# A change to a kernel

A Trainium2 kernel in raw Bass. Each change is traced through the code before it is run; then its result is given, and at the end why.

## The inputs

From the reference program:

~~~python
kernel_name = 'mk_audio_tower_d1_tok_audfeat256_r4_8f0d27'
~~~

The reference program's inputs, by name, type and shape:

~~~text
x: float32 [64, 1, 10240]
L0_tok_conv0_w: float32 [128, 1, 10]
L0_tok_conv0_b: float32 [128]
L0_tok_conv1_w: float32 [128, 128, 8]
L0_tok_conv1_b: float32 [128]
L0_tok_conv2_w: float32 [128, 128, 4]
L0_tok_conv2_b: float32 [128]
L0_tok_conv3_w: float32 [128, 128, 4]
L0_tok_conv3_b: float32 [128]
L0_tok_n0_w: float32 [128]
L0_tok_n0_b: float32 [128]
L0_tok_n1_w: float32 [128]
L0_tok_n1_b: float32 [128]
L0_tok_n2_w: float32 [128]
L0_tok_n2_b: float32 [128]
L0_tok_n3_w: float32 [128]
L0_tok_n3_b: float32 [128]
L0_tok_n4_w: float32 [128]
L0_tok_n4_b: float32 [128]
L0_tok_mlp_w1: float32 [128, 512]
L0_tok_mlp_b1: float32 [512]
L0_tok_mlp_w2: float32 [512, 512]
L0_tok_mlp_b2: float32 [512]
L0_tok_mlp_w3: float32 [512, 1]
L0_tok_mlp_b3: float32 [1]
L0_attn_Q: float32 [8, 32, 64]
L0_attn_K: float32 [8, 32, 64]
L0_attn_VO: float32 [8, 64, 64]
L0_ffn_hl_w: float32 [4, 16, 64]
L0_ffn_hl_b: float32 [4, 16]
L0_ffn_wq: float32 [4, 4, 16, 16]
L0_ffn_wk: float32 [4, 16, 16]
L0_ffn_wv: float32 [4, 16, 16]
L0_ffn_gate_w: float32 [4, 4, 64]
L0_ffn_gate_b: float32 [4, 4]
L0_ffn_ln_g: float32 [16]
L0_ffn_ln_b: float32 [16]
L0_ffn_fc1_w: float32 [16, 16]
L0_ffn_fc1_b: float32 [16]
L0_ffn_fc2_w: float32 [16, 16]
L0_ffn_fc2_b: float32 [16]
L0_ffn_fnorm_g: float32 [16]
L0_ffn_fnorm_b: float32 [16]
L0_ffn_fgate_w: float32 [4, 64]
~~~

## The kernel

This version passes the check below. Parts that the changes do not touch are left out, as marked.

~~~python
from contextlib import ExitStack
import numpy as np
import concourse.bass as bass
from concourse import mybir
F32 = mybir.dt.float32
BF16 = mybir.dt.bfloat16
F32R = mybir.dt.float32r
ALU = mybir.AluOpType
ACT = mybir.ActivationFunctionType
AX = mybir.AxisListType
P = 128
B = 64
C = 128
BANK = 512
# ... lines 15 to 19 left out
T = L3
TN = T // 2
DMLP = 512
G = 4
NGRP = B // G
WIN = K0 + 1
WROWS = 16
JW = P // WROWS
NQ = JW // 2
# ... lines 29 to 34 left out
def mark(eng, sem):
    eng.sem_inc(sem, 1)
# ... lines 37 to 51 left out
LATER = (("ident", P, (P,)), ("upto", P, (P,)), ("before", P, (P,)), ("centre", P, (P,)), ("iota", P, (TN + 1,)),
# ... lines 53 to 57 left out
def size(entries):
    return sum(int(np.prod(shape)) for _, _, shape in entries)
class Weights:
    def __init__(self, area, sem):
        self.place = {}
        for entries, at in ((MLP_KEPT, 0), (MLP_RAW, size(MLP_KEPT)), (LATER, size(MLP_KEPT))):
            for name, parts, shape in entries:
                n = int(np.prod(shape))
                v = area[0:parts, at:at + n]
                self.place[name] = v.rearrange("p (a b) -> p a b", b=shape[1]) if len(shape) == 2 else v
                at += n
# ... lines 69 to 71 left out
    def load(self, eng, d, entries, signal):
        for name, _, _ in entries:
# ... lines 74 to 83 left out
def conv_phase(nc, sem, d, wts, feat, spare):
    with ExitStack() as ph:
        def tmp(name, shape, dt=F32):
            return ph.enter_context(nc.sbuf_tensor("cv_" + name, shape, dt))
        HI, LO = 0, 1
        PASSES = ((HI, HI), (HI, LO), (LO, HI))
# ... lines 90 to 97 left out
        rows = tmp("rows", [P, NX * JW, WROWS])
        w0 = tmp("w0", [P, C])
        n0bw = tmp("n0bw", [P, C])
        w0f = tmp("w0f", [P, 2, C])
        w0s = tmp("w0s", [P, 2, 2, C], F32R)
        w0T = tmp("w0T", [C, P])
        n0w = tmp("n0w", [P, C])
        wmask = tmp("wmask", [P, P])
        rowsel = tmp("rowsel", [P, JW])
# ... lines 107 to 114 stand in the diff
        taps = {"c1": K1, "c2": K2, "c3": K3}
        w = feat[:, 0:(K1 + K2 + K3) * C].rearrange("p (k c) -> p k c", c=C)
        ws = tmp("ws", [P, 2, K1 + K2 + K3, C], F32R)
        first_tap = {"c1": 0, "c2": K1, "c3": K1 + K2}
        wmean = tmp("wmean", [P, 1 + K1 + K2 + K3])
        cols = tmp("cols", [P, 9])
        bc = tmp("bc", [P, 3])
        h0 = [tmp(f"h0_{i}", [P, 2, R0, M], F32R) for i in range(2)]
        h1 = tmp("h1", [P, 2, G, R1_, M], F32R)
# ... lines 124 to 139 stand in the diff
        s_pprep = sem("s_pprep")
        s_a0 = sem("s_a0")
        s_hi0 = sem("s_hi0")
        s_a0free = sem("s_a0free")
        s_halo0 = sem("s_halo0")
        s_z, s_zused = sem("s_z"), sem("s_zused")
        s_v = sem("s_v")
        s_sdx, s_rcx = sem("s_sdx"), sem("s_rcx")
        s_rows, s_tr = sem("s_rows"), sem("s_tr")
# ... lines 149 to 156 stand in the diff
        TILES = [("c1", 0), ("c2", 1), ("c1", 1), ("c3", 0), ("c1", 2), ("c2", 0), ("c1", 3)]
        SLOTS = len(TILES)
        COL = {"c1": (3, 4), "c2": (5, 6), "c3": (7, 8)}
        BIAS = {"c1": 0, "c2": 1, "c3": 2}
        def slots(i):
            if isinstance(i, int) and i == NGRP:
                return [(0, "c2", 1), (1, "c3", 0)]
            return [(t, k, a) for t, (k, a) in enumerate(TILES)
                    if not (isinstance(i, int) and i == 0 and (k, a) in (("c2", 1), ("c3", 0)))]
        def n_of(i, t):
            if isinstance(i, int) and i == 0:
                return {0: 1, 2: 2, 4: 3, 5: 4, 6: 5}[t]
            if isinstance(i, int) and i == NGRP:
                return SLOTS * NGRP - 1 + t
            return i * SLOTS + (t - 1)
        def n12_of(i, t):
            if isinstance(i, int) and i == 0:
                return n_of(i, t)
            if isinstance(i, int) and i == NGRP:
                return (SLOTS - 1) * NGRP
            return i * (SLOTS - 1) + (t - (1 if t >= 3 else 0))
        def bank_of(i, u, t):
            if isinstance(i, int):
                return (n_of(i, t) - 1) % 2
            return (u + t) % 2
        def prev(i, t):
            at = [x[0] for x in slots(i)].index(t)
            if at > 0:
                return (i,) + slots(i)[at - 1]
            if isinstance(i, int) and i == 0:
                return None
            return (i - 1, SLOTS - 1) + TILES[-1]
        def set_at(i, t):
            if TILES[t][0] != "c1":
                return None
            s = TILES[t][1] + 1
            if s == G and isinstance(i, int) and i == NGRP - 1:
                return None
            return i * G + s, s % 2, s == G
        def first_after(i, t, at):
            return t == min(x[0] for x in slots(i) if x[0] >= at)
        def ahead(i):
            return not isinstance(i, int) or i + 2 < NGRP
        def iterations(eng, body):
            body(0, 0)
            body(1, 1)
            with eng.Fori(1, NGRP // 2 - 1) as pair:
                for u in range(2):
                    body(pair * 2 + u, u)
            body(NGRP - 2, 0)
            body(NGRP - 1, 1)
        def part_of(kind, part, which):
            if kind == "c1":
                return h1[:, which, part, PAD2:PAD2 + S2 * S3, :]
# ... lines 211 to 222 left out
        def _(sp):
            sp.dma_start(xw[0][:, :], d["x"][:, 0, :]).then_inc(s_x, 16)
            for t, n in ((w0, "w0"), (wmask, "wmask"), (ident, "ident"), (cols, "cols"), (n0bw, "n0bw"),
# ... lines 226 to 233 left out
            with sp.Fori(0, NGRP // 2 - 1) as pair:
                for u in range(2):
                    sp.wait_ge(s_split, pair * 2 + (u + 1))
                    mark(sp, s_spmark)
# ... lines 238 to 240 left out
        def _(pool):
            def edges0(m, buf):
                pool.wait_ge(s_a0free, (m + 1) * NQ)
                mark(pool, s_poolmark)
                h, e = h0[buf], R0 - PAD1
                pool.tensor_copy(h[:, :, 0:PAD1, 1:M], h[:, :, e - PAD1:e, 0:M - 1]).then_inc(s_halo0, 1)
                pool.tensor_copy(h[:, :, e:R0, 0:M - 1], h[:, :, PAD1:2 * PAD1, 1:M]).then_inc(s_halo0, 1)
                for to, at in ((0, 4), (1, 3)):
                    pool.tensor_copy(h[:, :, to, 0:1], h[:, :, at, 0:1]).then_inc(s_halo0, 1)
                for to, at in ((e, e - 2), (e + 1, e - 3)):
                    pool.tensor_copy(h[:, :, to, M - 1:M], h[:, :, at, M - 1:M]).then_inc(s_halo0, 1)
            def edges(i, t, kind, part):
                pool.wait_ge(s_lo, n12_of(i, t))
                mark(pool, s_poolmark)
                if kind == "c1":
                    v, e = h1[:, :, part, :, :].unsqueeze(2), R1_ - 1
                else:
                    v, e = h2[:, :, 2 * part:2 * part + 2, :, :], R2 - 1
# ... lines 259 to 262 left out
            def spread(g):
                pool.wait_ge(s_rcx, g + 1)
                if not isinstance(g, int) or g > 0:
                    pool.wait_ge(s_tr, g)
                mark(pool, s_poolmark)
                pool.tensor_copy(rows[:, :, 0:WROWS - 1], rcx[:, :].unsqueeze(2).broadcast_to((P, NX * JW, WROWS - 1))).then_inc(s_rows, 1)
            def split(g, u):
                pool.wait_ge(s_xn, g + 1)
                if not isinstance(g, int) or g >= 2:
                    pool.wait_ge(s_a0, (g - 1) * (G * NQ))
                mark(pool, s_poolmark)
                pool.tensor_copy(xs[u][:, HI, :], xw[u][:, :]).then_inc(s_xhi, 1)
# ... lines 275 to 299 stand in the diff
            pe.transpose(pa[:, 0, 0:P], w0[:, :], ident[:, :]).then_inc(s_pprep, 1)
            pe.wait_ge(s_prep, 4)
            pe.matmul(pa[:, 1, 0:P], w0T[:, :], w0T[:, :], start=True, stop=True).then_inc(s_pprep, 1)
            pe.matmul(pa[:, 2, 0:3], onesm[:, :], cols[:, 0:3], start=True, stop=True).then_inc(s_pprep, 1)
            def stat_z(g, u, sets):
                pe.wait_ge(s_x, (g + 1) * 16)
                if sets is not None:
                    pe.wait_ge(s_a0free, sets)
# ... lines 308 to 317 left out
            def stat_t(g, sets):
# ... lines 319 to 321 left out
                mark(pe, s_pemark)
                for x in range(NX):
                    m = pe.transpose(pa[:, x // NT, (x % NT) * P:(x % NT + 1) * P],
                                     rows[:, x * JW:(x + 1) * JW, :].rearrange("p j r -> p (j r)"), ident[:, :])
                m.then_inc(s_tr, 1)
            def conv0(m, gp, s):
                x = xs[gp][:, :, s * CH0:(s + 1) * CH0]
                if not isinstance(m, int) or m > 0:
                    pe.wait_ge(s_a0free, m * NQ)
                for j in range(2):
                    for k, (a, b) in enumerate(PASSES):
                        for q in range(NQ):
                            rows_q = slice(q * 2 * WROWS, (q + 1) * 2 * WROWS)
                            mm = pe.matmul(pa[:, q, :].rearrange("p (b j m) -> p j b m", b=2, m=M)[:, j, :, :], w0s[rows_q, a, j, :],
                                           x[rows_q, b, :].rearrange("p (b m) -> p b m", m=M), start=(k == 0), stop=(k == 2))
                            if (j, k) == (1, 2):
# ... lines 338 to 354 stand in the diff
                if kind == "c1":
                    pe.wait_ge(s_halo0, (i * G + (part + 1)) * 6)
                    src = [h0[part % 2][:, :, k:k + S1 * (S2 * S3 - 1) + 1:S1, :] for k in range(K1)]
                elif kind == "c2":
                    pe.wait_ge(s_halo, (n12_of(i, 2) if part == 0 else n12_of(i - 1, 6)) * 4)
                    src = [h1[:, :, 2 * part:2 * part + 2, k:k + S2 * (S3 - 1) + 1:S2, :] for k in range(K2)]
                else:
                    pe.wait_ge(s_halo, ((SLOTS - 1) * NGRP if isinstance(i, int) and i == NGRP else n12_of(i, 1)) * 4)
                    src = [h2[:, :, :, k, :] for k in range(K3)]
                total = len(PASSES) * taps[kind]
# ... lines 365 to 377 stand in the diff
                    if s:
                        m, _, nxt = s
                        if nxt:
                            pe.wait_ge(s_split, i + 2)
                        if ahead(i) and part == 1:
                            pe.wait_ge(s_zused, i + 3)
                        if ahead(i) and part == 2:
                            pe.wait_ge(s_sdx, i + 3)
# ... lines 386 to 394 stand in the diff
                        stat_v(i + 2, (i * G + 3) * NQ)
                    if ahead(i) and (kind, part) == ("c1", 2):
                        stat_t(i + 2, (i * G + 4) * NQ)
            pe.wait_ge(s_prep, 5)
            for g in range(2):
                stat_z(g, g, None)
                stat_v(g, None)
                pe.wait_ge(s_sdx, g + 1)
                stat_t(g, None)
                pe.wait_ge(s_xn, g + 1)
            pe.wait_ge(s_w0prep, 4)
            pe.wait_ge(s_split, 1)
            conv0(0, 0, 0)
# ... lines 408 to 421 stand in the diff
                act.wait_ge(s_v, g + 1)
# ... lines 423 to 442 stand in the diff
                act.wait_ge(s_yn, n)
                act.activation(part_of(kind, part, HI), shaped(kind, yn[b][:, :]), ACT.Relu,
                               bias=cols[:, COL[kind][1]:COL[kind][1] + 1]).then_inc(s_relu, 1)
            def body(i, u):
                for t, kind, part in slots(i):
                    n, b = n_of(i, t), bank_of(i, u, t)
                    before = prev(i, t)
# ... lines 450 to 458 stand in the diff
                    if before and kind != "c1":
                        relu(*before, n - 1, 1 - b)
            act.wait_ge(s_w0, 8 * 16)
            act.wait_ge(s_prep, 1)
            deviation_x(0)
            deviation_x(1)
            take0(0, 0)
# ... lines 466 to 475 stand in the diff
            def prep(ins, sem=s_prep):
# ... lines 477 to 484 stand in the diff
            prep(dve.tensor_reduce(wmean[:, 0:1], w0[:, :], AX.X, ALU.add))
            prep(dve.tensor_scalar(wmean[:, 0:1], wmean[:, 0:1], 1.0 / C, None, ALU.mult))
            prep(dve.tensor_scalar(w0[:, :], w0[:, :], wmean[:, 0:1], None, ALU.subtract))
            dve.wait_ge(s_pprep, 1)
            prep(dve.tensor_copy(w0T[:, :], pa[:, 0, 0:P]))
            dve.wait_ge(s_pprep, 3)
            dve.tensor_tensor(gram[:, :], pa[:, 1, 0:P], wmask[:, :], ALU.mult)
            dve.tensor_scalar(selv[:, :], rowsel[:, :], 1.0 / (C - 1), None, ALU.mult)
            dve.tensor_tensor(bc[:, :], cols[:, 0:3], pa[:, 2, 0:3], ALU.subtract)
            prep(dve.tensor_tensor(w0[:, :], w0[:, :], n0w[:, :], ALU.mult))
            def products(g, u):
# ... lines 496 to 498 left out
                dve.tensor_tensor(prod[:, :].rearrange("p (a n) -> p a n", a=2), pa[:, 0:2, :],
                                  xw[u][:, :].rearrange("p (a n) -> p a n", a=2), ALU.mult).then_inc(s_zused, 1)
            def inverse_x(g):
                dve.wait_ge(s_sdx, g + 1)
                if not isinstance(g, int) or g > 0:
                    dve.wait_ge(s_rows, g)
                dve.reciprocal(rcx[:, :], sdx[:, :]).then_inc(s_rcx, 1)
            def normalise_x(g, u):
# ... lines 507 to 544 stand in the diff
                                  ALU.subtract).then_inc(s_lo, 1)
            def windows(i, u, t):
                if ahead(i) and first_after(i, t, 1):
                    products(i + 2, u)
                if ahead(i) and first_after(i, t, 3):
                    inverse_x(i + 2)
                if ahead(i) and t == 5:
                    normalise_x(i + 2, u)
            def body(i, u):
                for t, kind, part in slots(i):
# ... lines 555 to 569 stand in the diff
            inverse_x(0)
            prep(dve.tensor_tensor(w0[:, :], w0[:, :], n0bw[:, :], ALU.add), s_w0prep)
            prep(dve.tensor_tensor(w0f[:, :, :], w0[:, :].unsqueeze(1).broadcast_to((P, 2, C)),
                                   parity[:, :].unsqueeze(2).broadcast_to((P, 2, C)), ALU.mult), s_w0prep)
            prep(dve.tensor_copy(w0s[:, HI, :, :], w0f[:, :, :]), s_w0prep)
            prep(dve.tensor_tensor(w0s[:, LO, :, :], w0f[:, :, :], w0s[:, HI, :, :].bitcast(F32), ALU.subtract), s_w0prep)
            normalise_x(0, 0)
            products(1, 1)
            inverse_x(1)
            normalise_x(1, 1)
            dve.wait_ge(s_wts, 3 * 16)
            m = wmean[:, 1:]
            prep(dve.tensor_reduce(m, w[:, :, :], AX.X, ALU.add), s_wprep)
            prep(dve.tensor_scalar(m, m, 1.0 / C, None, ALU.mult), s_wprep)
            prep(dve.tensor_tensor(w[:, :, :], w[:, :, :], m.unsqueeze(2).broadcast_to((P, K1 + K2 + K3, C)), ALU.subtract), s_wprep)
            dve.tensor_copy(ws[:, HI, :, :], w[:, :, :]).then_inc(s_whi, 1)
            dve.wait_ge(s_whi, 1)
            prep(dve.tensor_tensor(ws[:, LO, :, :], w[:, :, :], ws[:, HI, :, :].bitcast(F32), ALU.subtract), s_wprep)
            take0(0, 0)
# ... lines 589 to 599 stand in the diff
    HI, LO = 0, 1
    PASSES = ((HI, HI), (HI, LO), (LO, HI))
    DM = DMLP
    KT = DM // P
    NT = B * T // BANK
    BT = BANK // T
    with ExitStack() as ph:
        def tmp(name, shape, dt=F32):
            return ph.enter_context(nc.sbuf_tensor("ml_" + name, shape, dt))
# ... lines 609 to 616 left out
        ones = tmp("ones", [P, 1])
        p1 = ph.enter_context(nc.psum_tensor("ml_p1", [P, 2, BANK], F32))
        p2 = ph.enter_context(nc.psum_tensor("ml_p2", [P, KT, BANK], F32))
        p3 = ph.enter_context(nc.psum_tensor("ml_p3", [P, B], F32))
# ... lines 621 to 629 left out
        def _(sp):
# ... lines 631 to 633 left out
        def _(pe):
            wts.wait_mlp(pe)
            pe.wait_ge(s_ws, 2)
            def body(it, r, has):
                c = it * 2 + r
                if has(0):
                    for m in range(KT):
# ... lines 641 to 643 left out
                        for i, (a, b) in enumerate(PASSES):
                            m1 = pe.matmul(p1[:, m % 2, :], w1s[:, a, m * P:(m + 1) * P], fs[r % 2][:, b, :], start=(i == 0), stop=(i == 2))
                        m1.then_inc(s_m1, 1)
                if has(2):
                    pe.wait_ge(s_acc, (c - 1) * KT)
                    for q in range(BT):
                        col = (c - 2) * BT + q
                        out = p3[:, col:col + 1] if isinstance(col, int) else p3[:, bass.ds(col, 1)]
                        m3 = pe.matmul(out, acc[r % 2][:, q * T:(q + 1) * T], ones[:, :], start=True, stop=True)
# ... lines 653 to 664 left out
        def _(act):
            wts.wait_mlp(act)
            def body(it, r, has):
                c = it * 2 + r
                for m in range(KT):
                    if has(0):
                        act.wait_ge(s_m1, c * KT + (m + 1))
                        ge(act, s_zs, (c - 1) * KT + (m + 1))
                        act.activation(z1[:, m, :], p1[:, m % 2, :], ACT.Gelu, bias=b12[:, 0, m:m + 1]).then_inc(s_g1, 1)
                for m in range(KT):
                    if has(1):
# ... lines 676 to 678 left out
                        act.activation(z2[1 - r % 2][:, m, :], p2[:, m, :], ACT.Gelu, bias=b12[:, 1, m:m + 1]).then_inc(s_g2, 1)
            steps(act, NT, 2, 2, body)
            act.wait_ge(s_m3, NT)
            act.activation(imp[:, :], p3[:, :], ACT.Sigmoid, bias=b3[:, 0:1]).then_inc(s_sig, 1)
        @block.vector
        def _(dve):
# ... lines 685 to 691 left out
            def body(it, r, has):
# ... lines 693 to 699 left out
                for m in range(KT):
                    if has(2):
                        dve.wait_ge(s_g2, (c - 2) * KT + (m + 1))
                        if m == 0:
                            ge(dve, s_m3, c - 3)
                            dve.tensor_scalar(acc[r % 2][:, :], z2[r % 2][:, m, :], w3[:, m:m + 1], None, ALU.mult).then_inc(s_acc, 1)
                        else:
                            dve.wait_ge(s_acc, (c - 2) * KT + m)
                            dve.scalar_tensor_tensor(acc[r % 2][:, :], z2[r % 2][:, m, :], w3[:, m:m + 1], acc[r % 2][:, :],
                                                     ALU.mult, ALU.add).then_inc(s_acc, 1)
# ... lines 710 to 718 left out
def pool_phase(nc, sem, wts, feat, imp, tok):
    NB = BANK // TN
    NT = B // NB
    with ExitStack() as ph:
        def tmp(name, shape, dt=F32):
            return ph.enter_context(nc.sbuf_tensor("po_" + name, shape, dt))
        ident, upto, before, centre, iota, gb = (wts[n] for n in ("ident", "upto", "before", "centre", "iota", "n4"))
        one = tmp("one", [P, P])
        epsc = tmp("epsc", [P, 1])
# ... lines 728 to 731 left out
        XB = BANK // P
        vcol = tmp("vcol", [P, 1])
        sd, rc = tmp("sd", [P, XB]), tmp("rc", [P, XB])
        diag = tmp("diag", [P, XB, P])
        fin = [tmp(f"fin{i}", [P, NB * T]) for i in range(2)]
        fT = [tmp(f"fT{i}", [P, NB * T]) for i in range(2)]
        pooled, cen, sq, yn = ([tmp(f"{n}{i}", [P, BANK]) for i in range(2)] for n in ("pooled", "cen", "sq", "yn"))
        pt = ph.enter_context(nc.psum_tensor("po_pt", [P, NB * T], F32))
        pp = ph.enter_context(nc.psum_tensor("po_pp", [P, BANK], F32))
        py = ph.enter_context(nc.psum_tensor("po_py", [P, 2, BANK], F32))
        pv = ph.enter_context(nc.psum_tensor("po_pv", [P, XB], F32))
        pr = ph.enter_context(nc.psum_tensor("po_pr", [P, BANK], F32))
        s_imp, s_sum = sem("po_imp"), sem("po_sum")
        s_fin, s_t, s_fT = sem("po_fin"), sem("po_t"), sem("po_fT")
        s_pool, s_pooled, s_cen, s_sq = sem("po_pool"), sem("po_pooled"), sem("po_cen"), sem("po_sq")
        s_var, s_dev, s_rec, s_norm, s_relu = (sem("po_" + n) for n in ("var", "dev", "rec", "norm", "relu"))
        s_cev = sem("po_cev")
        s_x, s_share, s_wm, s_diag, s_sp = (sem("po_" + n) for n in ("x", "share", "wm", "diag", "sp"))
        block = ph.enter_context(nc.Block())
        @block.gpsimd
        def _(pool):
            wts.wait(pool)
            pool.wait_ge(s_rec, 1)
            for j in range(NT):
                if j >= 2:
                    pool.wait_ge(s_pool, j - 1)
                for a in range(2):
                    ge(pool, s_wm, j)
                    pool.tensor_tensor(share[a][:, :, :], cs[:, a, j * NB:(j + 1) * NB].unsqueeze(2).broadcast_to((P, NB, TN)),
                                       iota[:, 0:TN].unsqueeze(1).broadcast_to((P, NB, TN)), ALU.subtract).then_inc(s_x, 1)
# ... lines 762 to 769 left out
        def _(pe):
            wts.wait(pe)
            pe.wait_ge(s_imp, 1)
            pe.matmul(pr[:, 0:B], one[:, :], imp[:, :], start=True, stop=True).then_inc(s_sum, 1)
            pe.wait_ge(s_imp, 3)
            pe.matmul(pp[:, 0:B], upto[:, :], imp[:, :], start=True, stop=True)
            pe.matmul(pp[:, B:2 * B], before[:, :], imp[:, :], start=True, stop=True).then_inc(s_sum, 1)
            def body(it, r, has):
                j = it * 2 + r
                if has(4):
                    pe.wait_ge(s_diag, j - 3)
                    ge(pe, s_norm, j - 4)
                    pe.matmul(pr[:, :], one[:, :], diag[:, :, :].rearrange("p x c -> p (x c)"), start=True, stop=True).then_inc(s_sp, 1)
                if has(3):
# ... lines 784 to 787 left out
                    m.then_inc(s_var, 1)
# ... lines 789 to 808 left out
        def _(act):
            wts.wait(act)
            def body(it, r, has):
# ... lines 812 to 817 left out
                if has(3):
                    act.wait_ge(s_var, j - 2)
                    ge(act, s_diag, j - 3)
                    act.activation(sd[:, :], pv[:, :], ACT.Sqrt, bias=epsc[:, 0:1]).then_inc(s_dev, 1)
# ... lines 822 to 827 left out
                if has(2):
                    act.wait_ge(s_cen, j - 1)
                    ge(act, s_var, j - 3)
                    act.activation(sq[r][:, :], py[:, r, :], ACT.Square).then_inc(s_sq, 1)
# ... lines 832 to 834 left out
        def _(dve):
# ... lines 836 to 840 left out
            dve.reciprocal(rsum[:, :], pr[:, 0:B]).then_inc(s_imp, 1)
            dve.wait_ge(s_imp, 2)
            dve.scalar_tensor_tensor(imp[:, :], imp[:, :], float(TN), rsum[:, :], ALU.mult, ALU.mult).then_inc(s_imp, 1)
# ... lines 844 to 847 left out
            def body(it, r, has):
# ... lines 849 to 853 left out
                if has(4):
# ... lines 855 to 857 left out
                    dve.tensor_tensor(yn[r][:, :], cen[r][:, :], pr[:, :], ALU.mult).then_inc(s_norm, 1)
                if has(3):
                    dve.wait_ge(s_dev, j - 2)
                    dve.reciprocal(rc[:, :], sd[:, :]).then_inc(s_rec, 1)
                    dve.wait_ge(s_rec, j - 1)
                    ge(dve, s_sp, j - 3)
                    dve.tensor_tensor(diag[:, :, :], ident.unsqueeze(1).broadcast_to((P, XB, P)),
                                      rc[:, :].unsqueeze(2).broadcast_to((P, XB, P)), ALU.mult).then_inc(s_diag, 1)
# ... lines 866 to 874 left out
def layernorm(dve, act, s_v, s_a, count, x, out, work, stat, groups, width, eps):
# ... lines 876 to 878 left out
    def vector():
        dve.tensor_reduce(stat[:, 0, 0:groups], xv, AX.X, ALU.add).then_inc(s_v, 1)
        dve.wait_ge(s_v, count + 1)
        dve.tensor_scalar(stat[:, 0, 0:groups], stat[:, 0, 0:groups], 1.0 / width, None, ALU.mult).then_inc(s_v, 1)
# ... lines 883 to 887 left out
        dve.reciprocal(stat[:, 1, 0:groups], stat[:, 1, 0:groups]).then_inc(s_v, 1)
        dve.wait_ge(s_v, count + 5)
        return dve.tensor_tensor(ov, ov, bc(stat[:, 1, 0:groups]), ALU.mult)
    def scalar():
# ... lines 892 to 894 left out
        act.activation(stat[:, 1, 0:groups], stat[:, 1, 0:groups], ACT.Sqrt, bias=eps, scale=1.0 / width).then_inc(s_a, 1)
    return vector, scalar
D = TN
H1, R1 = 8, 32
NH, NE, DH = 4, 4, 16
def norm_phase(nc, sem, name, tok, xn):
    with ExitStack() as ph:
        work = ph.enter_context(nc.sbuf_tensor(name + "_work", [P, B, D], F32))
        stat = ph.enter_context(nc.sbuf_tensor(name + "_stat", [P, 2, B], F32))
        epsc = ph.enter_context(nc.sbuf_tensor(name + "_eps", [P, 1], F32))
# ... lines 905 to 908 left out
        def _(dve):
# ... lines 910 to 914 left out
        def _(act):
            a()
def attn_phase(nc, sem, wts, xn, tok):
    GB = BANK // P
    NG = B // GB
    HB = P // R1
# ... lines 921 to 923 left out
    with ExitStack() as ph:
        def tmp(name, shape, dt=F32):
            return ph.enter_context(nc.sbuf_tensor("at_" + name, shape, dt))
        def bank(name, shape):
            return ph.enter_context(nc.psum_tensor("at_" + name, shape, F32))
        ident, wqk, vo = wts["ident"], wts["wqk"], wts["vo"]
# ... lines 930 to 945 left out
        s_pemark, s_poolmark = sem("at_pemark"), sem("at_poolmark")
        s_s, s_max, s_sub, s_exp, s_t, s_ev = (sem("at_" + n) for n in ("s", "max", "sub", "exp", "t", "ev"))
        s_pv, s_rs, s_ctx, s_ct, s_cev, s_pr, s_add = (sem("at_" + n) for n in ("pv", "rs", "ctx", "ct", "cev", "pr", "add"))
        PIECES = {(0, 1): 0, (1, 0): 1, (1, 1): 2, (2, 1): 3, (3, 0): 4}
        block = ph.enter_context(nc.Block())
        def before(it, r, slot):
# ... lines 952 to 961 left out
        def _(pool):
# ... lines 963 to 968 left out
        def _(pe):
# ... lines 970 to 983 left out
            def body(it, r, has):
                j, g, b4, gp = it * 8 + r, it * 2 + r // GB, r % GB, r // GB
                cols = slice(b4 * P, b4 * P + P)
                for hg in range(HG):
# ... lines 988 to 999 left out
                    if hg == 0 and has(3):
                        pe.wait_ge(s_ctx, j - 2)
                        pe.wait_ge(s_qev, before(it, r, 0))
# ... lines 1003 to 1005 left out
                    if hg == 0 and has(2):
# ... lines 1007 to 1010 left out
                        for h in range(H1):
                            at = (h % HB) * (D + 1)
# ... lines 1013 to 1026 left out
        def _(act):
# ... lines 1028 to 1067 left out
        def _(dve):
            for i in range(2):
                dve.memset(kT[i][:, :, :, :], 0.0).then_inc(s_zero, 1)
            def body(it, r, has):
                j = it * 8 + r
                for hg in range(HG):
# ... lines 1074 to 1082 left out
                    if hg == 0 and has(2):
# ... lines 1084 to 1086 left out
                        dve.reciprocal(q, o[:, :, :, D:D + 1].rearrange("p h i e -> p h (i e)")).then_inc(s_rs, 1)
                        dve.wait_ge(s_rs, j - 1)
                        ge(dve, s_ct, j - 3)
                        dve.tensor_tensor(cx[r % 2][:, :, :].rearrange("p (h i) e -> p h i e", h=HG), o[:, :, :, 0:D],
                                          q.unsqueeze(3).broadcast_to((P, HG, HB, D)), ALU.mult).then_inc(s_ctx, 1)
# ... lines 1092 to 1097 left out
def mix_phase(nc, sem, wts, xn, sxs, fx):
# ... lines 1099 to 1106 left out
    with ExitStack() as ph:
        def tmp(name, shape, dt=F32):
            return ph.enter_context(nc.sbuf_tensor("mx_" + name, shape, dt))
        def bank(name, shape):
            return ph.enter_context(nc.psum_tensor("mx_" + name, shape, F32))
        ident, causal, hlw, hlbc, hlb = (wts[n] for n in ("ident", "causal", "hlw", "hlb_col", "hlb"))
# ... lines 1113 to 1136 left out
        resid, epsc, zero = tmp("resid", [P, D]), tmp("epsc", [P, 1]), tmp("zero", [P, 1])
# ... lines 1138 to 1143 left out
        s_prep, s_xs, s_q, s_qev = (sem("mx_" + n) for n in ("prep", "xs", "q", "qev"))
        s_s, s_max, s_sub, s_exp, s_t, s_ev = (sem("mx_" + n) for n in ("s", "max", "sub", "exp", "t", "ev"))
        s_sv, s_sx, s_svev, s_pv, s_rs, s_raw, s_om = (sem("mx_" + n) for n in ("sv", "sx", "svev", "pv", "rs", "raw", "om"))
        s_pemark, s_poolmark = sem("mx_pemark"), sem("mx_poolmark")
# ... lines 1148 to 1154 left out
        def before(it, r, slot):
# ... lines 1156 to 1167 left out
        def _(pool):
# ... lines 1169 to 1179 left out
        def _(pe):
# ... lines 1181 to 1199 left out
            def body(it, r, has):
                j, g, b4, gp = it * 8 + r, it * 2 + r // GB, r % GB, r // GB
                cols = slice(b4 * P, b4 * P + P)
                for e in range(NE):
# ... lines 1204 to 1218 left out
                    if e == 0 and has(2):
# ... lines 1220 to 1223 left out
                        for h in range(NH * NE):
                            at = h * (DH + 1)
# ... lines 1226 to 1228 left out
                    if e == 0 and has(0):
                        pe.wait_ge(s_qev, before(it, r, 0))
                        ge(pe, s_gev, j - 3)
                        pe.matmul(pM[:, 0:D], xT[gp][:, cols], hlw[:, :], start=True, stop=True)
                        pe.matmul(pM[:, D:2 * D], sxT[gp][:, cols], wv[:, :], start=True, stop=True).then_inc(s_sv, 1)
# ... lines 1234 to 1240 left out
                    if e == 1 and has(3):
# ... lines 1242 to 1244 left out
                        pe.wait_ge(s_qev, before(it, r, 1))
# ... lines 1246 to 1254 left out
        def _(act):
            wts.wait(act)
            def take(g, k, gp):
# ... lines 1258 to 1260 left out
                elif k == 1:
                    act.activation(sxT[gp][:, :], pM[0:D, :], ACT.Identity, bias=hlbc[:, 0:1]).then_inc(s_qev, 1)
# ... lines 1263 to 1278 left out
            def mixture(it, r, has, e):
                if not has(2 * GB + r % GB):
                    return
                at, g, gp = (r % GB, e), it * 2 + r // GB - 2, r // GB
# ... lines 1283 to 1288 left out
                if at == (3, 0):
                    act.wait_ge(s_c, g * LINKS + 12)
                    act.activation(istd[:, :], istd[:, :], ACT.Sqrt, bias=epsc[:, 0:1], scale=1.0 / DH).then_inc(s_std, 1)
# ... lines 1292 to 1311 left out
        def _(dve):
# ... lines 1313 to 1316 left out
            dve.tensor_copy(causalb[:, :, :], causal[:, :].unsqueeze(1).broadcast_to((P, NH, P))).then_inc(s_prep, 1)
            dve.memset(zero[:, :], 0.0).then_inc(s_prep, 1)
            dve.wait_ge(s_prep, 2)
            for i in range(2):
                for part in range(2):
                    dve.tensor_copy(kT[i][part][:, :, :].rearrange("p n t -> p (n t)"), zero[:, 0:1].broadcast_to((P, NH * BANK))).then_inc(s_zero, 1)
            dve.memset(epsc[:, :], 1e-8)
            def take(g, k, gp):
# ... lines 1325 to 1327 left out
                if k != KP:
                    dve.scalar_tensor_tensor(qT[gp][:, WHICH[k], :], qhi[:, :].bitcast(F32), lorow[:, 0:1], pM[:, :],
                                             ALU.mult, ALU.add).then_inc(s_qev, 1)
# ... lines 1331 to 1338 left out
            def mixture(it, r, has, e):
                if not has(2 * GB + r % GB):
                    return
                at, g, gp = (r % GB, e), it * 2 + r // GB - 2, r // GB
# ... lines 1343 to 1385 left out
            def body(it, r, has):
                j = it * 8 + r
                for e in range(NE):
# ... lines 1389 to 1396 left out
                    if e == 0 and has(2):
                        dve.wait_ge(s_pv, j - 1)
                        o = pO[:, 0:NH * NE * (DH + 1)].rearrange("p (h e) -> p h e", h=NH * NE)
                        dve.reciprocal(rs[:, :], o[:, :, DH:DH + 1].rearrange("p h e -> p (h e)")).then_inc(s_rs, 1)
                        dve.wait_ge(s_rs, j - 1)
                        dve.tensor_tensor(raw[:, :, :], o[:, :, 0:DH], rs[:, :].unsqueeze(2).broadcast_to((P, NH * NE, DH)), ALU.mult).then_inc(s_raw, 1)
                        dve.wait_ge(s_raw, j - 1)
                        ge(dve, s_gt, j - 9)
                        dve.tensor_tensor(om[(r - 2) // GB % 2][:, (r - 2) % GB, :].rearrange("p (n e d) -> p n e d", n=NH, e=NE), raw[:, :, :].rearrange("p (n e) d -> p n e d", n=NH),
                                          msk[r % 2][:, :, :].unsqueeze(2).broadcast_to((P, NH, NE, DH)), ALU.mult).then_inc(s_om, 1)
# ... lines 1407 to 1429 left out
def token_phase(nc, sem, name, wts, src, out, two, dram=None):
    GB = BANK // P
    NT = B // GB
    WO = D if two else NH
    with ExitStack() as ph:
        def tmp(n, shape):
            return ph.enter_context(nc.sbuf_tensor(name + n, shape, F32))
        def bank(n, shape):
            return ph.enter_context(nc.psum_tensor(name + n, shape, F32))
        ident, wa, ba, wb = wts["ident"], wts["fc1"], wts["fc1b"], wts["fc2" if two else "fgate"]
# ... lines 1440 to 1448 left out
        s_xs, s_t, s_fT, s_msk, s_h, s_hr, s_hT, s_y, s_out = (
            sem(name + n) for n in ("xs", "t", "fTs", "msks", "h", "hrs", "hTs", "y", "out"))
        block = ph.enter_context(nc.Block())
        s_pemark, s_poolmark = sem(name + "pemark"), sem(name + "poolmark")
# ... lines 1453 to 1457 left out
        if not two:
            @block.sync
            def _(sp):
# ... lines 1461 to 1464 left out
                sp.wait_ge(s_dma, 16 * NT)
        @block.gpsimd
        def _(pool):
            def body(it, r, has):
                j = it * 2 + r
                if has(0):
# ... lines 1471 to 1473 left out
                    part = src[:, v:v + GB, :] if isinstance(v, int) else src[:, bass.ds(v, GB), :]
                    pool.tensor_copy(xs[r][:, :].rearrange("p (b n) -> p b n", b=GB), part).then_inc(s_xs, 1)
            steps(pool, NT, DEEP, 2, body)
        @block.tensor
        def _(pe):
            wts.wait(pe)
            def body(it, r, has):
# ... lines 1481 to 1493 left out
                if has(LAG):
# ... lines 1495 to 1500 left out
                    m.then_inc(s_y, 1)
            steps(pe, NT, DEEP, 2, body)
        @block.scalar
        def _(act):
            wts.wait(act)
            def body(it, r, has):
# ... lines 1507 to 1515 left out
                if two and has(1):
                    act.wait_ge(s_h, j)
                    ge(act, s_hT, j - 2)
                    act.activation(hr[1 - r][:, :], pH[:, 1 - r, :], ACT.Relu, bias=ba[:, 0:1]).then_inc(s_hr, 1)
# ... lines 1520 to 1524 left out
        def _(dve):
            wts.wait(dve)
            def body(it, r, has):
# ... lines 1528 to 1532 left out
                if two and has(1):
# ... lines 1534 to 1536 left out
                    dve.tensor_tensor(hT[1 - r][:, :], hr[1 - r][:, :], msk[1 - r][:, :], ALU.mult).then_inc(s_hT, 1)
                def at(t, lag):
# ... lines 1539 to 1543 left out
                if two and has(2):
                    dve.wait_ge(s_y, j - 1)
# ... lines 1546 to 1548 left out
                    dve.tensor_tensor(h, pY[:, r, 0:GB * WO].rearrange("p (b n) -> p b n", b=GB),
                                      bb.unsqueeze(1).broadcast_to((P, GB, WO)), ALU.add).then_inc(s_out, 1)
# ... lines 1551 to 1557 left out
                if not two and has(1):
                    dve.wait_ge(s_y, j)
# ... lines 1560 to 1563 left out
                    dve.tensor_tensor(lg[1 - r][:, :, :], y, top[:, :].unsqueeze(2).broadcast_to((P, GB, NH)), ALU.subtract).then_inc(s_out, 1)
# ... lines 1565 to 1575 left out
def hidden_phase(nc, sem, wts, hx):
    GR = B * NH
    with ExitStack() as ph:
        def tmp(name, shape):
            return ph.enter_context(nc.sbuf_tensor("hi_" + name, shape, F32))
        epsc = tmp("eps", [P, 1])
# ... lines 1582 to 1589 left out
        def _(act):
# ... lines 1591 to 1594 left out
            act.activation(istd[:, :], istd[:, :], ACT.Sqrt, bias=epsc[:, 0:1], scale=1.0 / DH).then_inc(s_a, 1)
        @block.vector
        def _(dve):
            wts.wait(dve)
            dve.memset(epsc[:, :], 1e-8).then_inc(s_c, 1)
# ... lines 1600 to 1604 left out
            dve.reciprocal(istd[:, :], istd[:, :]).then_inc(s_c, 1)
            dve.wait_ge(s_c, 4)
            dve.tensor_tensor(hv, hv, istd[:, :].unsqueeze(2).broadcast_to((P, GR, DH)), ALU.mult).then_inc(s_c, 1)
# ... lines 1608 to 1612 left out
def ffn_all(nc, sem, wts, tok, out):
    with ExitStack() as ph:
        def buf(name, shape):
            return ph.enter_context(nc.sbuf_tensor("f_" + name, shape, F32))
# ... lines 1617 to 1650 left out
    tok = {k[len("L0_tok_"):]: v for k, v in a.items() if k.startswith("L0_tok_")}
# ... lines 1652 to 1709 left out
def audio_tower(nc, d, out):
    with ExitStack() as ctx:
        marks = {}
        def sem(name):
            for engine in ("pemark", "poolmark", "spmark"):
                if name.endswith(engine):
                    if engine not in marks:
                        marks[engine] = ctx.enter_context(nc.semaphore(engine))
                    return marks[engine]
            return ctx.enter_context(nc.semaphore(name))
        tok = ctx.enter_context(nc.sbuf_tensor("tok", [P, B, TN], F32))
# ... lines 1721 to 1746 left out
~~~

## The check

Each version is built for the chip and then run in the instruction-level simulator with its race detector on. The run must end, and the outputs must be finite and agree with the reference within bounds. A version can fail by a data race, a semaphore race, a deadlock, NaN or inf, wrong values, a read of memory that it has not written, or a refusal by the build. The simulator fills memory that was never written with NaN and refuses most reads of bytes that still belong to an earlier tile. The race detector takes semaphore waits and drains, with what follows from them, as order. Queue order serves between TensorE's matmuls and transposes, except in the row-tile case below; on another engine it does not order a compute instruction's write after an earlier compute instruction's read, whatever the distance. It also counts as data races, when nothing orders them, two engines on one PSUM bank and 32-partition quadrant, reads included; two matmuls from different row tiles of one tiling mode into one bank and quadrant; and two Pool instructions in which different Q7 cores both read or both write the same 16 partitions, the cores being counted from each operand's start partition. A wait on an engine's compute instruction covers its earlier compute instructions. Most reads of SBUF or PSUM bytes last written under another tensor's name are refused, padding included.

## Change 1, to the kernel above

~~~diff
--- before.py
+++ after.py
@@ -107,8 +107,7 @@
         parity = tmp("parity", [P, 2])
         gram = tmp("gram", [P, P])
         selv = tmp("selv", [P, JW])
-        vcol = tmp("vcol", [P, 1])
-        ones = tmp("ones", [P, P])
+        onesv = tmp("onesv", [P, P])
         onesm = tmp("onesm", [P, P])
         ident = tmp("ident", [P, P])
         epsc = tmp("epsc", [P, 1])
@@ -124,16 +123,11 @@
         h2 = tmp("h2", [P, 2, G, R2, M], F32R)
         y, sq, yn = ([spare[:, (2 * k + i) * BANK:(2 * k + i + 1) * BANK] for i in range(2)] for k in range(3))
         NT = BANK // P
-        sd = tmp("sd", [P, NT])
-        rc = tmp("rc", [P, NT])
-        rch = tmp("rch", [P, NT], F32R)
-        rcl = tmp("rcl", [P, NT])
-        diag = spare[:, 6 * BANK:7 * BANK].rearrange("p (x c) -> p x c", c=P)
+        mhalf = tmp("mhalf", [P, 1])
         act3 = spare[:, 7 * BANK:8 * BANK]
         pa = ph.enter_context(nc.psum_tensor("pa", [P, NQ, BANK], F32))
         pc = ph.enter_context(nc.psum_tensor("pc", [P, 2, BANK], F32))
-        pv = ph.enter_context(nc.psum_tensor("pv", [P, NT], F32))
-        pr = ph.enter_context(nc.psum_tensor("pr", [P, BANK], F32))
+        pv = ph.enter_context(nc.psum_tensor("pv", [P, 2, BANK], F32))
         s_w0, s_wts, s_x = sem("s_w0"), sem("s_wts"), sem("s_x")
         s_prep = sem("s_prep")
         s_w0prep, s_wprep, s_whi = sem("s_w0prep"), sem("s_wprep"), sem("s_whi")
@@ -149,8 +143,8 @@
         s_xn = sem("s_xn")
         s_split, s_xhi = sem("s_split"), sem("s_xhi")
         s_tile, s_y, s_sq, s_var = sem("s_tile"), sem("s_y"), sem("s_sq"), sem("s_var")
-        s_rch, s_rcl, s_ones = sem("s_rch"), sem("s_rcl"), sem("s_ones")
-        s_sd, s_rc, s_diag, s_bc, s_yn = sem("s_sd"), sem("s_rc"), sem("s_diag"), sem("s_bc"), sem("s_yn")
+        s_half = sem("s_half")
+        s_sd, s_rc, s_yn = sem("s_sd"), sem("s_rc"), sem("s_yn")
         s_relu, s_act, s_lo = sem("s_relu"), sem("s_act"), sem("s_lo")
         s_halo = sem("s_halo")
         s_poolmark, s_pemark, s_spmark = sem("s_poolmark"), sem("s_pemark"), sem("s_spmark")
@@ -275,25 +269,37 @@
                 pool.wait_ge(s_xhi, g + 1)
                 mark(pool, s_poolmark)
                 pool.tensor_tensor(xs[u][:, LO, :], xw[u][:, :], xs[u][:, HI, :].bitcast(F32), ALU.subtract).then_inc(s_split, 1)
+            def inverse(n, b):
+                pool.wait_ge(s_sd, n)
+                mark(pool, s_poolmark)
+                pool.tensor_tensor(sq[b][:, :], sq[b][:, :], mhalf[:, 0:1].broadcast_to((P, BANK)), ALU.pow).then_inc(s_rc, 1)
             def body(i, u):
                 for t, kind, part in slots(i):
+                    n, b = n_of(i, t), bank_of(i, u, t)
+                    before = prev(i, t)
+                    if before:
+                        inverse(n - 1, 1 - b)
                     if set_at(i, t):
                         edges0(set_at(i, t)[0], set_at(i, t)[1])
-                    before = prev(i, t)
+                    if ahead(i) and t == 6:
+                        split(i + 2, u)
                     if before and before[2] != "c3":
                         edges(*before)
                     if ahead(i) and first_after(i, t, 3):
                         spread(i + 2)
-                if ahead(i):
-                    split(i + 2, u)
+            pool.wait_ge(s_half, 1)
             pool.memset(rows[:, :, WROWS - 1:WROWS], 1.0)
             for g in range(2):
                 spread(g)
                 split(g, g)
             edges0(0, 0)
             iterations(pool, body)
+            n = n_of(NGRP, 0)
+            inverse(n - 1, n % 2)
             edges(*prev(NGRP, 0))
+            inverse(n, (n - 1) % 2)
             edges(*prev(NGRP, 1))
+            inverse(n + 1, n % 2)
         @block.tensor
         def _(pe):
             pe.wait_ge(s_prep, 3)
@@ -338,17 +344,10 @@
                                 mm.then_inc(s_a0, 1)
             def var(n, b):
                 pe.wait_ge(s_sq, n)
-                if not isinstance(n, int) or n > 1:
-                    pe.wait_ge(s_sd, n - 1)
-                for x in range(NT):
-                    m = pe.matmul(pv[:, x:x + 1], sq[b][:, x * P:(x + 1) * P], vcol[:, :], start=True, stop=True)
-                m.then_inc(s_var, 1)
-            def spread(n):
-                pe.wait_ge(s_diag, n)
-                if not isinstance(n, int) or n > 1:
-                    pe.wait_ge(s_yn, n - 1)
-                pe.matmul(pr[:, :], ones[:, :], diag[:, :, :].rearrange("p x c -> p (x c)"), start=True, stop=True).then_inc(s_bc, 1)
-            def tile(i, u, t, kind, part, var_at=None, spread_at=None):
+                if not isinstance(n, int) or n > 2:
+                    pe.wait_ge(s_sd, n - 2)
+                pe.matmul(pv[:, b, :], onesv[:, :], sq[b][:, :], start=True, stop=True).then_inc(s_var, 1)
+            def tile(i, u, t, kind, part, var_at):
                 n, b = n_of(i, t), bank_of(i, u, t)
                 if not isinstance(n, int) or n > 2:
                     pe.wait_ge(s_y, n - 2)
@@ -365,13 +364,9 @@
                 for at in range(total):
                     if at == var_at and prev(i, t):
                         var(n - 1, 1 - b)
-                    if at == spread_at and prev(i, t):
-                        spread(n - 1)
                     (a, c), k = PASSES[at // taps[kind]], at % taps[kind]
                     m = pe.matmul(pc[:, b, :], ws[:, a, first_tap[kind] + k, :], src[k][:, c], start=(at == 0), stop=(at == total - 1))
                 m.then_inc(s_tile, 1)
-                if spread_at == total:
-                    spread(n - 1)
             def body(i, u):
                 for t, kind, part in slots(i):
                     s = set_at(i, t)
@@ -386,9 +381,7 @@
                         if ahead(i) and part == 3:
                             pe.wait_ge(s_xn, i + 3)
                         conv0(m, 1 - u if nxt else u, 0 if nxt else part + 1)
-                    total = len(PASSES) * taps[kind]
-                    var_at, spread_at = (0, 13) if s else (5, 12)
-                    tile(i, u, t, kind, part, var_at, spread_at)
+                    tile(i, u, t, kind, part, 0 if s else 5)
                     if ahead(i) and (kind, part) == ("c1", 0):
                         stat_z(i + 2, u, (i * G + 2) * NQ)
                     if ahead(i) and (kind, part) == ("c1", 1):
@@ -408,14 +401,9 @@
             pe.wait_ge(s_wprep, 4)
             iterations(pe, body)
             n = n_of(NGRP, 0)
-            var(n - 1, n % 2)
-            spread(n - 1)
-            tile(NGRP, 0, 0, "c2", 1)
-            var(n, (n - 1) % 2)
-            spread(n)
-            tile(NGRP, 0, 1, "c3", 0)
+            tile(NGRP, 0, 0, "c2", 1, 0)
+            tile(NGRP, 0, 1, "c3", 0, 0)
             var(n + 1, n % 2)
-            spread(n + 1)
         @block.scalar
         def _(act):
             def deviation_x(g):
@@ -423,20 +411,18 @@
                 if not isinstance(g, int) or g > 0:
                     act.wait_ge(s_rcx, g)
                 act.activation(sdx[:, :], pa[:, 0, 0:NX * JW], ACT.Sqrt, bias=epsc[:, 0:1]).then_inc(s_sdx, 1)
-            def take0(m, buf):
-                for q in range(NQ):
+            def take0(m, buf, qs=range(NQ)):
+                for q in qs:
                     act.wait_ge(s_a0, m * NQ + (q + 1))
                     act.activation(phases0(buf, HI, q), windows0(q), ACT.Relu).then_inc(s_hi0, 1)
             def square(n, b, kind):
                 act.wait_ge(s_tile, n)
                 if not isinstance(n, int) or n > 2:
-                    act.wait_ge(s_var, n - 2)
+                    act.wait_ge(s_yn, n - 2)
                 act.activation(sq[b][:, :], pc[:, b, :], ACT.Square, bias=bc[:, BIAS[kind]:BIAS[kind] + 1]).then_inc(s_sq, 1)
-            def deviation(n):
+            def deviation(n, b):
                 act.wait_ge(s_var, n)
-                if not isinstance(n, int) or n > 1:
-                    act.wait_ge(s_rc, n - 1)
-                act.activation(sd[:, :], pv[:, :], ACT.Sqrt, bias=epsc[:, 0:1]).then_inc(s_sd, 1)
+                act.activation(sq[b][:, :], pv[:, b, :], ACT.Identity, bias=epsc[:, 0:1]).then_inc(s_sd, 1)
             def relu(i, t, kind, part, n, b):
                 if kind == "c3":
                     return
@@ -450,9 +436,11 @@
                     if ahead(i) and first_after(i, t, 3):
                         deviation_x(i + 2)
                     if set_at(i, t):
-                        take0(set_at(i, t)[0], set_at(i, t)[1])
+                        take0(set_at(i, t)[0], set_at(i, t)[1], range(0, 2))
                     if before:
-                        deviation(n - 1)
+                        deviation(n - 1, 1 - b)
+                    if set_at(i, t):
+                        take0(set_at(i, t)[0], set_at(i, t)[1], range(2, NQ))
                     if before and kind == "c1":
                         relu(*before, n - 1, 1 - b)
                     square(n, b, kind)
@@ -466,10 +454,10 @@
             iterations(act, body)
             for t, kind, part in slots(NGRP):
                 n, b = n_of(NGRP, t), bank_of(NGRP, 0, t)
-                deviation(n - 1)
+                deviation(n - 1, 1 - b)
                 relu(*prev(NGRP, t), n - 1, 1 - b)
                 square(n, b, kind)
-            deviation(n)
+            deviation(n, b)
         @block.vector
         def _(dve):
             done = {}
@@ -477,8 +465,8 @@
                 ins.then_inc(sem, 1)
                 done[sem.name] = done.get(sem.name, 0) + 1
                 dve.wait_ge(sem, done[sem.name])
-            prep(dve.memset(ones[:, :], 1.0), s_ones)
-            dve.memset(vcol[:, :], 1.0 / (C - 1))
+            dve.memset(mhalf[:, :], -0.5).then_inc(s_half, 1)
+            dve.memset(onesv[:, :], 1.0 / (C - 1))
             dve.memset(onesm[:, :], 1.0 / C)
             dve.memset(epsc[:, :], EPS)
             dve.wait_ge(s_w0, 8 * 16)
@@ -507,38 +495,35 @@
                 dve.wait_ge(s_tr, g + 1)
                 x = xw[u][:, :].rearrange("p (a n) -> p a n", a=2)
                 dve.tensor_tensor(x, pa[:, 0:2, :], x, ALU.mult).then_inc(s_xn, 1)
-            def take0(m, buf):
-                for q in range(NQ):
+            def take0(m, buf, qs=range(NQ)):
+                for q in qs:
                     dve.wait_ge(s_hi0, m * NQ + (q + 1))
                     dve.scalar_tensor_tensor(phases0(buf, LO, q), windows0(q), 0.0, phases0(buf, HI, q).bitcast(F32),
                                              ALU.max, ALU.subtract).then_inc(s_a0free, 1)
-            def inverse(n):
-                dve.wait_ge(s_sd, n)
-                dve.reciprocal(rc[:, :], sd[:, :]).then_inc(s_rc, 1)
-                dve.wait_ge(s_rc, n)
-                blocks = (P, NT, P)
-                dve.tensor_tensor(diag[:, :, :], ident[:, :].unsqueeze(1).broadcast_to(blocks),
-                                  rc[:, :].unsqueeze(2).broadcast_to(blocks), ALU.mult).then_inc(s_diag, 1)
             def centre(n, b, kind):
                 dve.wait_ge(s_sq, n)
                 dve.tensor_scalar(y[b][:, :], pc[:, b, :], bc[:, BIAS[kind]:BIAS[kind] + 1], None, ALU.add).then_inc(s_y, 1)
             def normalise(i, t, kind, part, n, b):
-                dve.wait_ge(s_bc, n)
+                dve.wait_ge(s_rc, n)
                 two = prev(i, t) and prev(*prev(i, t)[:2])
                 if two:
                     dve.wait_ge(s_relu, n12_of(two[0], two[1]))
                 g = COL[kind][0]
-                dve.scalar_tensor_tensor(yn[b][:, :], y[b][:, :], cols[:, g:g + 1], pr[:, :], ALU.mult,
+                dve.scalar_tensor_tensor(yn[b][:, :], y[b][:, :], cols[:, g:g + 1], sq[b][:, :], ALU.mult,
                                          ALU.mult).then_inc(s_yn, 1)
-            def finish(i, t, kind, part, n, b):
+            def finish(i, t, kind, part, n, b, between=None):
                 dve.wait_ge(s_yn, n)
                 bias = cols[:, COL[kind][1]:COL[kind][1] + 1]
                 if kind == "c3":
                     dst = feat[:, (i - 1) * G * T:i * G * T] if isinstance(i, int) else feat[:, bass.ds((i - 1) * (G * T), G * T)]
                     dve.tensor_scalar(dst, yn[b][:, :], bias, 0.0, ALU.add, ALU.max)
+                    if between:
+                        take0(*between)
                     return
                 ge(dve, s_lo, n12_of(i, t) - 1)
                 dve.tensor_scalar(act3[:, :], yn[b][:, :], bias, 0.0, ALU.add, ALU.max).then_inc(s_act, 1)
+                if between:
+                    take0(*between)
                 dve.wait_ge(s_act, n12_of(i, t))
                 dve.wait_ge(s_relu, n12_of(i, t))
                 dve.tensor_tensor(part_of(kind, part, LO), shaped(kind, act3[:, :]), part_of(kind, part, HI).bitcast(F32),
@@ -555,15 +540,16 @@
                     n, b = n_of(i, t), bank_of(i, u, t)
                     before = prev(i, t)
                     windows(i, u, t)
+                    late = None
                     if set_at(i, t):
-                        take0(set_at(i, t)[0], set_at(i, t)[1])
-                    if before:
-                        inverse(n - 1)
+                        m, buf, _ = set_at(i, t)
+                        take0(m, buf, range(0, 3) if before else range(NQ))
+                        late = (m, buf, range(3, NQ))
                     if kind != "c1":
                         centre(n, b, kind)
                     if before:
                         normalise(*before, n - 1, 1 - b)
-                        finish(*before, n - 1, 1 - b)
+                        finish(*before, n - 1, 1 - b, late)
                     if kind == "c1":
                         centre(n, b, kind)
             products(0, 0)
@@ -589,11 +575,9 @@
             iterations(dve, body)
             for t, kind, part in slots(NGRP):
                 n, b = n_of(NGRP, t), bank_of(NGRP, 0, t)
-                inverse(n - 1)
                 normalise(*prev(NGRP, t), n - 1, 1 - b)
                 finish(*prev(NGRP, t), n - 1, 1 - b)
                 centre(n, b, kind)
-            inverse(n)
             normalise(NGRP, t, kind, part, n, b)
             finish(NGRP, t, kind, part, n, b)
 def mlp_phase(nc, sem, d, wts, feat, imp):
~~~

### Trace

1. Hunks in order.
- H1: `vcol` [P,1] and `ones` [P,P] become `onesv` [P,P].
- H2: `sd`, `rc`, `rch`, `rcl` and the `diag` view go; `mhalf` [P,1] arrives. `pv` becomes [P,2,BANK], and `pr` is gone.
- H3: `s_rch`, `s_rcl`, `s_ones`, `s_diag`, `s_bc` go; `s_half` arrives.
- H4 (Pool): new `inverse(n, b)`, a `pow` in place on `sq[b]` that raises `s_rc`; `split` moves to t == 6, before `edges`; a tail of three inverses.
- H5 (PE): `var` is one matmul into `pv[:, b, :]`, gated by `s_sd` at n-2; `spread(n)` goes; `tile` takes a required `var_at`.
- H6, H7 (PE): the `spread` calls inside `tile` go; `var_at` is 0 or 5.
- H8 (PE tail): the free-standing `var(n - 1, ...)` and `var(n, ...)` go; both tail tiles get `var_at` 0.
- H9 to H11 (Act): `take0` by ranges; `square` gated by `s_yn`; `deviation(n, b)` writes `sq[b]` with Identity plus eps.
- H12 to H15 (DVE): memsets changed, `inverse` removed, `normalise` waits `s_rc` and reads `sq[b]`, `finish` runs a late `take0`; the tail loses its inverses.

2. PSUM space and bank conflicts. JW = 128 // 16 = 8 and NQ = 4, so `pa` is 4 banks, `pc` 2 and `pv` 2, which makes 8 of the 8 banks of the Trainium skill's PSUM page. The old layout was 4+2+1+1. `pv[:, b, :]` is one whole bank, so `var(n)` writes the bank that `deviation(n-1)` is not reading. Reuse comes two tiles later and `pe.wait_ge(s_sd, n - 2)` covers the Act read. No bank is shared by two engines unordered here.

3. Life of `sq[b]`. For tile n: Act `square(n)` raises `s_sq`; PE `var(n)` waits `s_sq` n, reads `sq[b]` and raises `s_var`; Act `deviation(n, b)` waits `s_var` n and overwrites `sq[b]`; Pool waits `s_sd` n, applies `pow` and raises `s_rc`; DVE waits `s_rc` n, reads and raises `s_yn`. Does `square(n+2)` overwrite too early? `act.wait_ge(s_yn, n - 2)` is at the end of that chain, so each access is ordered by a semaphore.

4. New operands. `mhalf` is written by `dve.memset(mhalf[:, :], -0.5).then_inc(s_half, 1)`, and Pool does `pool.wait_ge(s_half, 1)` before its first instruction. The `pow` touches only SBUF, so the rule that GpSimd cannot access PSUM is kept. `onesv` is filled on DVE before the later `s_prep` increments that PE waits for with `pe.wait_ge(s_prep, 3)`. The value is (var + eps)^-0.5 on every partition, because each column of `onesv` sums all channels over C-1. The numbers are sound.

5. Can the split `take0` lock up in the body? Take i = 1, t = 0, n = 1*7 - 1 = 6, m = 1*4 + 1 = 5. PE issues `conv0(5)` and then tile 6, whose `var(5)` sits at index 0. Act takes quarters 0 and 1, then `deviation(5)` waits `s_var` 5. DVE takes 0 and 1, then waits in its range(0, 3) for quarter 2's `s_hi0`, which Act raises after `deviation(5)`. PE's tile 6 waits `s_y` 4 and `s_halo0` (1*4+1)*6 = 30, the edges of set 4, both from the preceding slots. So `var(5)` is issued, Act goes on, Pool's `inverse(5)` comes before `edges0(5)`, and DVE's `normalise` passes before the late quarter 3 that `edges0(5)` needs. There is no cycle.

6. i = 0, t = 0: `before` is None, so DVE takes all four quarters and `finish` is not called; nothing is taken twice. The moved `split(i + 2, u)` at t == 6 waits `s_xn` i+3, raised by `normalise_x` at t == 5, and `s_a0` (i+1)*16, which the conv0 sets through i*4+3 meet; both lie earlier.

7. Halo waits inside `tile` in the body: `var` is now reached only after them in every tile. For t = 1 (c2, part 1) the wait is `n12_of(i - 1, 6)`, the tile two back, since t = 0 lies between. Its variance was issued in tile t = 0. For t = 3 (c3) the wait is `n12_of(i, 1)`, also two back, with its variance issued in t = 2. For t = 5 the wait is `n12_of(i, 2)`, three back (two in group 0). In the body no tile waits for the edges of the tile just before it.

8. The tail has a different spacing: `slots(NGRP)` is `[(0, "c2", 1), (1, "c3", 0)]`, with no c1 tile between. NGRP = 64 // 4 = 16. The tail's first tile has n = `n_of(16, 0)` = 7*16 - 1 = 111, and its predecessor is (15, 6, "c1", 3) with n = 15*7 + 5 = 110. Is `var(110)` issued before tile 111 waits for the halo of tile 110? The old code had `var(n - 1, n % 2)` and `spread(n - 1)` ahead of that tile. The new call is `tile(NGRP, 0, 0, "c2", 1, 0)`.

9. Follow that call. PE first waits `s_y` 109, which is met. Then the c2 branch, with part 1, does `pe.wait_ge(s_halo, ... n12_of(i - 1, 6)) * 4)`. `n12_of(15, 6)` = 15*6 + 5 = 95, so the threshold is 380. Only after it comes `for at in range(total): if at == var_at and prev(i, t): var(n - 1, 1 - b)`. So `var(110)` stands behind the wait for 380.

10. Who brings `s_halo` to 380? The increments inside `edges` stand in lines left out, but the factor 4 fits one call per c1 or c2 tile, and the 95th such call is that of (15, 6): `edges(*prev(NGRP, 0))` in Pool's tail. Before it stands `inverse(n - 1, n % 2)` = `inverse(110, 1)`, waiting `s_sd` 110. `edges` itself waits `s_lo` 95, which needs DVE `finish` of tile 110, behind `normalise`'s `s_rc` 110. `s_sd` 110 comes from Act's tail `deviation(110, ...)`, behind `act.wait_ge(s_var, 110)`. `s_var` 110 is raised only by `var(110)`.

11. Could another PE instruction supply it? The body's last `var` is `var(109)`, in tile (15, 6). After `iterations(pe, body)` the only printed calls are the two tail tiles and `var(n + 1, n % 2)`, which is `var(112)`. PE takes its instructions in program order, and the skill's reorder window pulls ahead only LDWEIGHTS, so the matmul of `var(110)` cannot pass the wait. The ring is closed: PE on `s_halo`, Pool on `s_sd`, Act on `s_var`, DVE on `s_rc`.

12. The second tail tile repeats it: c3 waits `(SLOTS - 1) * NGRP` * 4 = 384, the edges of tile 111, while `var(111)` stands at index 0 after that wait.

13. Remaining: `yn[b]` is still guarded by `s_relu`; `act3` by `s_lo`; the late `take0` waits `s_hi0` per quarter. Whether left-out lines still name `vcol` or `ones` is not visible.

14. Weighing. The ring of steps 9 to 11 is met on every schedule, once the 16 groups are through. No unordered access was found in the body before it. The forecast is that the run stops in the convolution phase's tail with PE, Act, Pool and DVE waiting on each other.

Verdict before the run: it deadlocks (chance of passing: 3 in 100).

### Result

The version failed with a data race.

~~~text
RaceCondition: Single-core race (core 0)
READ(tok) without proper synchronization with prior op WRITE(tok) which is DVE instruction #45, but this READ is only synchronized with DVE instructions through #44.
Prior Instruction I-3467 : DVE TensorScalarPtr wait:S[s_sq]>=2 out=[dt.float32@tok_set+512:[[4096, 128], [1, 512]]] in=[dt.float32@pc_set+512:[[1024, 128], [1, 512]], dt.float32@cv_bc_set:[[3, 128], [1, 1]]] op0=AluOpType.add reverse0=False op1=AluOpType.bypass reverse1=False apply_transpose=False is_tensor_scalar_addr=False is_scalar_tensor_tensor=False is_tensor_tensor_scan=False negate_second_output=False  update:S[s_y]++1
Current Instruction I-3478 : DVE TensorScalarPtr wait:S[s_rc]>=2 out=[dt.float32@tok_set+2560:[[4096, 128], [1, 512]]] in=[dt.float32@tok_set+512:[[4096, 128], [1, 512]], dt.float32@cv_cols_set+3:[[9, 128], [1, 1]], dt.float32@tok_set+1536:[[4096, 128], [1, 512]]] op0=AluOpType.mult reverse0=False op1=AluOpType.mult reverse1=False apply_transpose=False is_tensor_scalar_addr=False is_scalar_tensor_tensor=True is_tensor_tensor_scan=False negate_second_output=False  update:S[s_yn]++1
~~~

## Trying a fix

I-3467 is `centre(2)`, DVE instruction #45: it writes `y[1]` and raises `s_y`. I-3478 is `normalise(2)`, which reads that buffer after `s_rc` reaches 2 and raises `s_yn`. The change moved `s_rc` to Pool and dropped the DVE `inverse(n)`. The new chain `s_sq`, `s_var`, `s_sd`, `s_rc` never passes `centre(n)`; the old one passed the DVE reciprocal and `s_diag`, both later than it. `normalise(n)` has to wait for `s_y` n. Placing that there covers body and tail, where `centre(112)` stands directly before its reader. Separately, steps 9 to 12 hold: `var(110)` and `var(111)` stand behind the halo waits for 380 and 384, so both must go ahead of the tail tiles.

~~~diff
--- before.py
+++ after.py
@@ -402,6 +402,8 @@
             iterations(pe, body)
             n = n_of(NGRP, 0)
-            tile(NGRP, 0, 0, "c2", 1, 0)
-            tile(NGRP, 0, 1, "c3", 0, 0)
+            var(n - 1, n % 2)
+            tile(NGRP, 0, 0, "c2", 1, None)
+            var(n, (n - 1) % 2)
+            tile(NGRP, 0, 1, "c3", 0, None)
             var(n + 1, n % 2)
         @block.scalar
@@ -506,4 +508,5 @@
             def normalise(i, t, kind, part, n, b):
                 dve.wait_ge(s_rc, n)
+                dve.wait_ge(s_y, n)
                 two = prev(i, t) and prev(*prev(i, t)[:2])
                 if two:
~~~

`centre(n)` always precedes `normalise(n)` on DVE, so the wait for `s_y` n can be met and orders the read. An earlier issued `centre(n + 1)` only adds a later increment from the same engine. In the tail each variance runs once, before the halo wait that depends on it, with banks 1 and 0 as Act and Pool expect. No memory is added. The risk left is another order lost with the removed DVE waits, or accuracy of the Pool `pow`. Chance of passing: 83 in 100.

The patched version passed the check.

The pass confirms the two changes together; neither hunk was run alone, so the hang is not proven by a run, and the patched version was not run on a chip. The patch cures the order and gives up only the tail's `var_at` 0. The forecast's "each variance runs once, before the halo wait that depends on it" fits `var(110)` and `var(111)` only: `var(112)` follows both tiles, in bank 1, with no halo wait behind it.

## Why change 1 failed

The message supplies the rule: the checker does not take DVE queue order as ordering a read after an earlier write. Before the change, `dve.wait_ge(s_rc, n)` waited for a DVE increment issued after `centre(n)`, and so covered it.

Tile 1 escaped because PE waits `s_zused` 3 before `var(1)`, and `products(2, 0)` follows `centre(1)`.

For the chip, the Trainium skill's VectorE page measures stale same-engine reads but says that one intervening DVE op removes them. `inverse_x(2)` and three `take0` quarters lie between the reported pair, so there probably only the checker objects (not run). In the tail no DVE op stands between `centre(110)`, `centre(111)` or `centre(112)` and its reader, so there the order should be kept for the chip too.

The tail's rule is that PE takes waits and matmuls in program order: a matmul that a wait's increment depends on has to be issued before that wait.

The trace in hindsight. No step visited `y[b]`. Step 3 followed only `sq[b]`, and step 13 checked `yn[b]`, `act3` and `take0`. Step 14 then said "No unordered access was found in the body before it", without having checked the first tensor operand of `normalise`.

Step 1 did note that H4 has Pool raise `s_rc` and that the DVE `inverse` is gone, but did not ask what else the old `s_rc` wait ordered. The printed code answers it: `centre` raises `s_y`, and in the failing version only PE's `pe.wait_ge(s_y, n - 2)` waits for it, in a tile after `var(n)` has been issued.

The hang of steps 8 to 12 holds on a recount: 110, 95 and 380 agree with the code. It lies in the tail, long after tile 2, so the race stopped the run first. That each `edges` call raises `s_halo` by four is inferred from the factor 4, since those increments stand in left-out lines.

To carry over. When an increment moves from the waiting engine to another engine, list every earlier access on the waiting engine that the old wait covered. For each one that a later access conflicts with, a read after a write as here or a write after a read or a write, and that is not a pair which TensorE's queue order covers, check that another wait or an explicit drain still covers it, and add one where none does.
